# A change to a kernel

A Trainium2 kernel in Tile for eight cores. Each change is traced through the code before it is run; then its result is given, and at the end why.

## The inputs

From the reference program:

~~~python
kernel_name = 'mk_adaln_ffn_d1_seqx_r4_5651e8'
_drawn_inputs = setup_float32
def setup_float32(seed: int=0):
    np.random.seed(seed)
    _w = jnp.asarray
    def _rec_inputs():
        import jax
        import jax.numpy as jnp
        _rk = jax.random.key(0)
        x = 7.22e-05 + 1 * jax.random.normal(jax.random.fold_in(_rk, 1), (8, 512, 256), jnp.float32)
        _lenS = 512 - jax.random.randint(jax.random.fold_in(_rk, 7), (8,), 0, max(1, 512 // 4) + 1, jnp.int32)
        _lenS2 = 512 - jax.random.randint(jax.random.fold_in(_rk, 8), (8,), 0, max(1, 512 // 4) + 1, jnp.int32)
        cond_2048 = 0.997298 + 0.498944 * jax.random.normal(jax.random.fold_in(_rk, 11), (8, 512), jnp.float32)
        return (x, cond_2048)
    x, cond_2048 = _rec_inputs()
    def _L0_cond_setup():
        import jax, jax.numpy as jnp
        import numpy as np
        EPS_IN = 1e-05
        EPS_DM = 1e-08
        def _dcoef(weight, style):
            return jax.lax.rsqrt(jnp.einsum('oi,bi->bo', jnp.square(weight), jnp.square(style)) + EPS_DM)
        key = jax.random.key(0)
        ks = jax.random.split(key, 7)
        B, S, H = (8, 256, 256)
        lim = 1.0 / np.sqrt(H)
        u = lambda k, shp: jax.random.uniform(k, shp, jnp.float32, -lim, lim)
        return {'x': jax.random.normal(ks[0], (B, S, H), jnp.float32), 'q_weight': u(ks[1], (H, H)), 'k_weight': u(ks[2], (H, H)), 'v_weight': u(ks[3], (H, H)), 'w_weight': u(ks[4], (H, H)), 'u_weight': u(ks[5], (H, H)), 'styles': jax.random.normal(ks[6], (B, 2 * H), jnp.float32) * 0.5 + 1.0, 'num_heads': 16}
    _L0_cond_all = _L0_cond_setup()
    _L0_cond_in = {k: v for k, v in _L0_cond_all.items() if k in ('q_weight', 'k_weight', 'v_weight', 'w_weight', 'u_weight')}
    del _L0_cond_all
    def _L0_ffn_setup():
        import jax, jax.numpy as jnp
        import numpy as np
        INT8_MAX = 127.0
        def _absmax_scale(x, axes):
            amax = jnp.max(jnp.abs(x), axis=axes, keepdims=True)
            return jnp.maximum(amax, 1e-12) / INT8_MAX
        key = jax.random.key(0)
        k1, k2 = jax.random.split(key)
        lhs = jax.random.normal(k1, (4, 2048, 256), dtype=jnp.float32)
        rhs = jax.random.normal(k2, (256, 256), dtype=jnp.float32)
        return {'lhs': lhs, 'rhs': rhs}
    _L0_ffn_all = _L0_ffn_setup()
    _L0_ffn_in = {k: v for k, v in _L0_ffn_all.items() if k in ('rhs',)}
    del _L0_ffn_all
    return {'x': x, 'cond_2048': cond_2048, 'L0_cond_q_weight': _L0_cond_in['q_weight'], 'L0_cond_k_weight': _L0_cond_in['k_weight'], 'L0_cond_v_weight': _L0_cond_in['v_weight'], 'L0_cond_w_weight': _L0_cond_in['w_weight'], 'L0_cond_u_weight': _L0_cond_in['u_weight'], 'L0_ffn_rhs': _L0_ffn_in['rhs']}
def setup_float32(seed=0):
    import zlib
    import numpy as np
    out = dict(_drawn_inputs(seed))
    spreads = {}
    factors = {}
    for name, (base, spread) in spreads.items():
        noise = np.random.default_rng([zlib.crc32(name.encode()), seed]).standard_normal(out[name].shape)
        drawn = base * np.exp(spread * noise) if base else spread * noise
        out[name] = jnp.asarray(drawn.astype(out[name].dtype))
    for name, factor in factors.items():
        out[name] = (out[name] * factor).astype(out[name].dtype)
    return out
def setup_inputs():
    return {k: jnp.asarray(v).astype(jnp.bfloat16) for k, v in setup_float32(0).items()}
~~~

## The kernel

This version passes the check below.

~~~python
from concourse import bass, mybir
from concourse.libnrt import (
    PhysicalAddress,
    get_dma_mask_from_physical,
    logical_to_physical_core_id,
)
BF = mybir.dt.bfloat16
F16 = mybir.dt.float16
F32 = mybir.dt.float32
I32 = mybir.dt.int32
ACT = mybir.ActivationFunctionType
ALU = mybir.AluOpType
AX = mybir.AxisListType
ENG = mybir.EngineType
GROUP = [list(range(8))]
SAFE = 64.0
def input_shard_spec():
    ranks = ("core_a", "core_b", "hbm")
    return {"x": (ranks, None, None), "cond_2048": (ranks, None)}
def _core0_of(arm):
    first = arm.logical - arm.logical % 8
    return logical_to_physical_core_id(first, arm.node_id_4, trn_type="TRN2")
def kernel(tc, ins, outs):
    nc = tc.nc
    V, S, T, G = nc.vector, nc.scalar, nc.tensor, nc.gpsimd
    x_in, cond = ins["x"], ins["cond_2048"]
    out = outs[0]
    with (
        tc.sbuf_pool(name="sb", bufs=1) as sb,
        tc.tile_pool(name="work", bufs=2) as wk,
        tc.tile_pool(name="ps", bufs=2, space=bass.MemoryType.PSUM) as ps,
    ):
        every = sb.tile([128, 8, 4, 256], BF, name="every")
        o_all = sb.tile([128, 4, 256], BF, name="o_all")
        with tc.collective(replica_groups=GROUP, shared_outs=[every[:]], sems=4) as cc:
            with tc.manual_schedule():
                _compute(tc, ins, sb, wk, ps, o_all)
            _deliver(tc, cc, every, o_all, out)
def _deliver(tc, cc, every, o_all, out):
    nc = tc.nc
    out_v = out.rearrange("r (p j) n -> p r j n", j=4)
    for arm in tc.SwitchCoreId([ENG.Pool, ENG.SP], n=256):
        rank = arm.logical % 8
        dst = _core0_of(arm)
        for j in range(4):
            recv = cc.sems[j]
            if rank == 0:
                if j == 0:
                    cc.wait_entry_barrier(synchronizes=[every[:]])
                nc.sync.dma_start(out=out_v[:, 0, j, :], in_=o_all[:, j, :])
                inc = 0
                for r in range(1, 8):
                    src = logical_to_physical_core_id(arm.logical + r, arm.node_id_4, trn_type="TRN2")
                    inc += bin(get_dma_mask_from_physical(src, dst)).count("1")
                cc.wait_inc(recv, inc, acquire=[every[:, :, j, :]])
                nc.sync.dma_start(out=out_v[:, 1:8, j, :], in_=every[:, 1:8, j, :])
            else:
                pa = PhysicalAddress.from_phys(dst, node_id=arm.node_id_4)
                cc.remote_dma(
                    every[:, rank, j, :], o_all[:, j, :], remote_sem=recv, pid=pa.pnc,
                    routing_id=pa.rid, dma_engine_mask=get_dma_mask_from_physical(int(arm) % 128, dst),
                )
def _compute(tc, ins, sb, wk, ps, o_all):
    nc = tc.nc
    V, S, T, G = nc.vector, nc.scalar, nc.tensor, nc.gpsimd
    x_in, cond = ins["x"], ins["cond_2048"]
    def bank(shape, dt, name, tag="m"):
        return ps.tile(shape, dt, name=name, tag=tag, bufs={"s": 3, "pvsm": 1, "m": 1}[tag])
    x = sb.tile([128, 4, 256], BF, name="x")
    sB = sb.tile([128, 512], BF, name="sB")
    x_v = x_in[0].rearrange("(p j) h -> p j h", j=4)
    w = {n: sb.tile([128, 2, 256], BF, name="w_" + n) for n in "qkvwu"}
    rhs = sb.tile([128, 2, 256], BF, name="rhs")
    def load_w(eng, n):
        eng.dma_start(out=w[n][:], in_=ins["L0_cond_%s_weight" % n].rearrange("(c p) h -> p c h", p=128))
    nc.sync.dma_start(out=x[:, 0:2, :], in_=x_v[:, 0:2, :])
    nc.scalar.dma_start(out=sB[:], in_=cond[0, :].partition_broadcast(128))
    load_w(nc.scalar, "q")
    load_w(nc.sync, "k")
    nc.sync.dma_start(out=x[:, 2:4, :], in_=x_v[:, 2:4, :])
    for n in "vwu":
        load_w(nc.sync, n)
    nc.sync.dma_start(out=rhs[:], in_=ins["L0_ffn_rhs"].rearrange("(c p) n -> p c n", p=128))
    S.preload_act_table_set("natural_log_exp_and_others")
    zero = sb.tile([128, 512], BF, name="zero")
    V.memset(zero[:], 0.0)
    ident = sb.tile([128, 128], BF, name="ident")
    G.affine_select(
        out=ident[:], in_=zero[:, 0:128], compare_op=ALU.not_equal, fill=1.0, base=0,
        pattern=[[-1, 128]], channel_multiplier=1,
    )
    ones = sb.tile([128, 2, 32], BF, name="ones")
    V.memset(ones[:], 0.0)
    V.memset(ones[:, 0, 0:16], 1.0)
    V.memset(ones[:, 1, 16:32], 1.0)
    e5 = sb.tile([128, 1], F32, name="e5")
    V.memset(e5[:], 1e-5)
    e8 = sb.tile([128, 1], F32, name="e8")
    V.memset(e8[:], 1e-8)
    wqk = sb.tile([128, 2, 2, 512], BF, name="wqk")
    wqk2 = sb.tile([128, 2, 2, 512], BF, name="wqk2")
    vaug = sb.tile([128, 4, 512], BF, name="vaug")
    V.memset(wqk[:], 0.0)
    G.memset(wqk2[:], 0.0)
    kone = sb.tile([128, 1], F32, name="kone")
    V.memset(kone[:], 0.0)
    blk = sb.tile([128, 32], BF, name="blk")
    V.memset(blk[:], 1.0)
    G.memset(vaug[:], 0.0)
    identh = sb.tile([128, 128], F16, name="identh")
    onerow = sb.tile([128, 128], F32, name="onerow")
    def late_constants():
        for j in range(4):
            G.affine_select(
                out=kone[:], in_=kone[:], compare_op=ALU.not_equal, fill=1.0,
                base=-(32 * j + 16), pattern=[[0, 1]], channel_multiplier=1,
            )
        G.affine_select(out=blk[:], in_=blk[:], compare_op=ALU.is_ge, fill=0.0, base=0, pattern=[[-32, 32]], channel_multiplier=1)
        G.affine_select(out=blk[:], in_=blk[:], compare_op=ALU.is_ge, fill=0.0, base=15, pattern=[[32, 32]], channel_multiplier=-1)
        G.tensor_copy(identh[:], ident[:])
        G.memset(onerow[:], 1.0)
    late_constants()
    def spin(n, cols=512):
        wp = bank([128, 512], F32, "wp", "pvsm")
        for _ in range(n):
            T.matmul(wp[:, 0:cols], zero[:, 0:128], zero[:, 0:cols])
    spin(7)
    scol_p = bank([128, 4], F32, "scol_p")
    for i in range(4):
        T.matmul(scol_p[:, i : i + 1], sB[0:1, i * 128 : (i + 1) * 128], ones[0:1, 0, 0:1])
    scol = sb.tile([128, 4], F32, name="scol")
    scol2 = sb.tile([128, 2], BF, name="scol2")
    S.copy(scol[:], scol_p[:])
    S.activation(scol2[:], scol_p[:, 0:2], ACT.Square)
    xs = sb.tile([128, 4, 256], BF, name="xs")
    st = sb.tile([128, 4, 6], F32, name="st")
    mv = sb.tile([128, 4, 2], F32, name="mv")
    rstd = sb.tile([128, 4], F32, name="rstd")
    xn = sb.tile([128, 4, 256], BF, name="xn")
    xT = sb.tile([128, 2, 512], BF, name="xT")
    def stats(j):
        V.tensor_tensor(xs[:, j, :], x[:, j, :], sB[:, 0:256], ALU.mult)
        V.bn_stats(st[:, j, :], xs[:, j, :])
    def aggregate(h):
        for j in (2 * h, 2 * h + 1):
            V.bn_aggr(mv[:, j, :], st[:, j, :])
    def root(h):
        s = slice(2 * h, 2 * h + 2)
        S.activation(rstd[:, s], mv[:, s, 1], ACT.Ln, bias=e5[:])
        S.activation(rstd[:, s], rstd[:, s], ACT.Exp, scale=-0.5)
    def scale_x(j):
        V.tensor_scalar(xn[:, j, :], xs[:, j, :], mv[:, j, 0:1], rstd[:, j : j + 1], ALU.subtract, ALU.mult)
    stats(0)
    stats(1)
    aggregate(0)
    def spread(ap, e):
        return ap.rearrange("p c (o j e d) -> p (c o) j e d", o=2, j=4, e=2)[:, :, :, e, :]
    def slots(ap, e):
        return ap.rearrange("p c (o e j s) -> p (c o) e j s", o=2, e=2, j=4)[:, :, e, :, 0:16]
    def flip_w(src, name, tag="m"):
        p_ = bank([128, 2, 256], BF, name, tag)
        for oc in range(2):
            for c in range(2):
                T.transpose(p_[:, c, oc * 128 : (oc + 1) * 128], src[:, oc, c * 128 : (c + 1) * 128], ident[:])
        return p_
    wt = {}
    for i, nm in ((1, "k"), (0, "q")):
        wt[i] = flip_w(w[nm], "wqk_p", "s")
    dqk = sb.tile([128, 4, 2], F32, name="dqk")
    def demod_qk(gs):
        d_p = bank([128, 4, 2], F32, "d_p")
        for g in gs:
            for i in range(2):
                for c in range(2):
                    T.matmul(
                        d_p[:, g, i : i + 1], wqk2[:, i, c, g * 128 : (g + 1) * 128],
                        scol2[:, c : c + 1], start=(c == 0), stop=(c == 1),
                    )
        gs = slice(gs[0], gs[-1] + 1)
        return d_p[:, gs, :], dqk[:, gs, :]
    def copy_q(e):
        S.copy(slots(wqk[:, 0], e), spread(wt[0][:], e))
    def square_q(e):
        S.activation(slots(wqk2[:, 0], e), spread(wt[0][:], e), ACT.Square)
    def square_k(e):
        V.tensor_tensor(slots(wqk2[:, 1], e), slots(wqk[:, 1], e), slots(wqk[:, 1], e), ALU.mult)
    for e in range(2):
        V.tensor_copy(slots(wqk[:, 1], e), spread(wt[1][:], e))
    root(0)
    scale_x(0)
    scale_x(1)
    copy_q(0)
    square_q(0)
    copy_q(1)
    square_k(0)
    square_k(1)
    spin(4, 256)
    xt_p = bank([128, 2, 1024], BF, "xt_p", "s")
    for i in range(2):
        for c in range(2):
            T.transpose(xt_p[:, c, i * 128 : (i + 1) * 128], xn[:, i, c * 128 : (c + 1) * 128], ident[:])
    d0, dq0 = demod_qk([0])
    S.activation(dq0, d0, ACT.Ln, bias=e8[:])
    V.tensor_copy(xT[:, 0, 0:256], xt_p[:, 0, 0:256])
    S.copy(xT[:, 1, 0:256], xt_p[:, 1, 0:256])
    S.activation(dq0, dq0, ACT.Exp, scale=-0.5)
    square_q(1)
    spin(4, 256)
    stats(2)
    qkT = sb.tile([128, 2, 4, 512], BF, name="qkT")
    qT, kT = qkT[:, 0], qkT[:, 1]
    def project(g, h, tag="m"):
        ts = slice(h * 256, h * 256 + 256)
        p_ = bank([128, 2, 256], F32, "qk_p", tag)
        for i in range(2):
            for c in range(2):
                T.matmul(p_[:, i, :], wqk[:, i, c, g * 128 : (g + 1) * 128], xT[:, c, ts], start=(c == 0), stop=(c == 1))
        V.tensor_tensor(qkT[:, :, g, ts], p_[:], dqk[:, g, :].unsqueeze(2).to_broadcast([128, 2, 256]), ALU.mult)
    def project_first():
        ts = slice(0, 256)
        for i in (1, 0):
            p_ = bank([128, 256], F32, "qk_p", "s")
            for c in range(2):
                T.matmul(p_[:], wqk[:, i, c, 0:128], xT[:, c, ts], start=(c == 0), stop=(c == 1))
            if i:
                V.tensor_scalar(kT[:, 0, ts], p_[:], dqk[:, 0, 1:2], None, ALU.mult)
            else:
                S.activation(qT[:, 0, ts], p_[:], ACT.Copy, scale=dqk[:, 0, 0:1])
    wvT = sb.tile([128, 2, 256], BF, name="wvT")
    def project_v(h, tag="m"):
        v_p = bank([128, 2, 256], F32, "v_p", tag)
        for k2 in range(2):
            for c in range(2):
                kt = h * 2 + k2
                T.matmul(v_p[:, k2, :], xT[:, c, kt * 128 : (kt + 1) * 128], wvT[:, c, :], start=(c == 0), stop=(c == 1))
        for e in range(2):
            src = v_p[:].rearrange("p c (o j e d) -> p (c o) j e d", o=2, j=4, e=2)[:, :, :, e, :]
            dst = vaug[:, h * 2 : h * 2 + 2, :].rearrange("p c (o e j s) -> p (c o) e j s", o=2, e=2, j=4)
            V.tensor_copy(dst[:, :, e, :, e * 16 : e * 16 + 16], src)
    def score(s_ap, u, j, kt):
        oc, q0, nq, e = u[:4]
        r = slice(32 * j, 32 * j + 32)
        T.matmul(s_ap, kT[r, oc * 2 + e, kt * 128 : (kt + 1) * 128], qT[r, oc * 2 + e, q0 : q0 + nq])
    def qk(us):
        nq, kts = us[0][2], us[0][4]
        tiles = [bank([128, 2, len(kts), nq], F32, "s_p", "s") for _ in us]
        fill(us, tiles)
        return tiles
    def fill(us, tiles):
        for k, kt in enumerate(us[0][4]):
            for u, s_p in zip(us, tiles):
                for j2 in range(2):
                    score(s_p[:, j2, k, :], u, u[5] * 2 + j2, kt)
    def expo(s_p, u):
        pt = wk.tile([128, 2, len(u[4]), u[2]], BF, name="pt", bufs=10)
        S.activation(pt[:], s_p[:], ACT.Exp, scale=0.25)
        return pt
    acc = {}
    def weigh(u, pts, pvsm=None):
        oc, q0, nq, e, kts, _ = u
        if pvsm is None:
            if (oc, q0) not in acc:
                acc[oc, q0] = bank([128, 2, nq], F32, "pvsm", "pvsm")
            pvsm = acc[oc, q0]
        for k, kt in enumerate(kts):
            first, last = e == 0 and kt == 0, e == 1 and kt == 3
            for part in range(2):
                for j in range(4):
                    r = slice(32 * j, 32 * j + 32)
                    c0 = (oc * 2 + e) * 128 + 32 * j
                    lhs = ones[:, e, :] if part else vaug[:, kt, c0 : c0 + 32]
                    T.matmul(
                        pvsm[r, part, :], lhs, pts[j // 2][:, j % 2, k, :], start=first and part == 0, stop=last,
                        tile_position=(0, 32 * j), skip_group_check=True,
                    )
    def keep(u, n):
        pvsm = acc[u[0], u[1]]
        for _ in range(n):
            for j in range(4):
                T.matmul(
                    pvsm[32 * j : 32 * j + 32, 1, :], ones[:, 0, :], zero[:, 0 : u[2]], start=False, stop=False,
                    tile_position=(0, 32 * j), skip_group_check=True,
                )
    ats = {}
    rec = {}
    def unload(oc, q0):
        pvsm = acc.pop((oc, q0))
        nq = pvsm.shape[2]
        rec[oc, q0] = sb.tile([128, 2, nq], F32, name="r%d_%d" % (oc, q0))
        V.tensor_copy(rec[oc, q0][:], pvsm[:])
    def invert(oc, q0, lo):
        r_ = rec[oc, q0][:, 1, lo : lo + 128]
        V.reciprocal(r_, r_)
    def normalise(oc, q0):
        r_ = rec[oc, q0]
        at = sb.tile([128, r_.shape[2]], BF, name="at%d_%d" % (oc, q0))
        V.scalar_tensor_tensor(at[:], r_[:, 0, :], cvec[:, oc : oc + 1], r_[:, 1, :], ALU.mult, ALU.mult)
        ats[oc, q0] = at
    def normalise_last(oc, q0):
        pvsm = acc.pop((oc, q0))
        r_ = sb.tile([128, 128], F32, name="rl")
        at = sb.tile([128, 128], BF, name="at%d_%d" % (oc, q0))
        S.activation(r_[:], pvsm[:, 1, :], ACT.Ln)
        S.activation(r_[:], r_[:], ACT.Exp, scale=-1.0)
        V.scalar_tensor_tensor(at[:], pvsm[:, 0, :], cvec[:, oc : oc + 1], r_[:], ALU.mult, ALU.mult)
        ats[oc, q0] = at
    d2 = sb.tile([128, 6], F32, name="d2")
    cvec = sb.tile([128, 2], F32, name="cvec")
    wvT2 = sb.tile([128, 2, 256], BF, name="wvT2")
    wsc = {n: sb.tile([128, 2, 256], BF, name="wsc" + n) for n in "wu"}
    wwT = sb.tile([128, 2, 256], BF, name="wwT")
    wuT = sb.tile([128, 2, 256], BF, name="wuT")
    M = sb.tile([128, 2, 256], BF, name="M")
    ws = {}
    def square_v():
        V.tensor_tensor(wvT2[:], wvT[:], wvT[:], ALU.mult)
    def style_w(n):
        ws[n] = sb.tile([128, 2, 256], F32, name="ws" + n)
        for oc in range(2):
            G.tensor_tensor(ws[n][:, oc, :], w[n][:, oc, :], sB[:, 256:512], ALU.mult)
    def sum_w(n, i):
        for oc in range(2):
            junk = wk.tile([128, 256], BF, name="junk")
            V.scalar_tensor_tensor(
                junk[:], ws[n][:, oc, :], 1.0, ws[n][:, oc, :], ALU.mult, ALU.mult,
                accum_out=d2[:, i + oc : i + oc + 1],
            )
    def demod_v():
        dv_p = bank([128, 2], F32, "dv_p")
        for oc in range(2):
            for c in range(2):
                T.matmul(dv_p[:, oc : oc + 1], wvT2[:, c, oc * 128 : (oc + 1) * 128], scol2[:, c : c + 1], start=(c == 0), stop=(c == 1))
        V.tensor_copy(d2[:, 0:2], dv_p[:])
    def demod():
        S.activation(d2[:], d2[:], ACT.Ln, bias=e8[:])
        S.activation(d2[:], d2[:], ACT.Exp, scale=-0.5)
    def scale_w():
        V.tensor_tensor(cvec[:], d2[:, 0:2], scol[:, 2:4], ALU.mult)
        for i, n in ((2, "w"), (4, "u")):
            for oc in range(2):
                V.tensor_scalar(wsc[n][:, oc, :], w[n][:, oc, :], d2[:, i + oc : i + oc + 1], None, ALU.mult)
    def flip_u():
        p_ = flip_w(wsc["u"], "wut_p")
        for c in range(2):
            V.tensor_scalar(wuT[:, c, :], p_[:, c, :], cvec[:, c : c + 1], None, ALU.mult)
    def flip_ww():
        p_ = flip_w(wsc["w"], "wwt_p")
        V.tensor_copy(wwT[:], p_[:])
    def merge():
        m_p = bank([128, 2, 256], F32, "m_p")
        for hc in range(2):
            for c in range(2):
                T.matmul(m_p[:, hc, :], w["v"][:, c, hc * 128 : (hc + 1) * 128], wuT[:, c, :], start=(c == 0), stop=(c == 1))
        V.tensor_copy(M[:], m_p[:])
    ramax = sb.tile([128, 2], F32, name="ramax")
    rsc = sb.tile([128, 2], F32, name="rsc")
    rinv = sb.tile([128, 2], F32, name="rinv")
    rq = sb.tile([128, 2, 256], F16, name="rq")
    rqT = sb.tile([128, 2, 256], BF, name="rqT")
    dg = sb.tile([128, 2, 128], F32, name="dg")
    rrow = sb.tile([128, 256], F32, name="rrow")
    def rhs_a():
        p_ = bank([128, 2, 256], BF, "rt_p")
        for kc in range(2):
            for c in range(2):
                T.transpose(p_[:, c, kc * 128 : (kc + 1) * 128], rhs[:, kc, c * 128 : (c + 1) * 128], ident[:])
        V.tensor_reduce(ramax[:], p_[:], AX.X, ALU.max, apply_absolute_value=True)
        V.tensor_scalar(rsc[:], ramax[:], 1e-12, 1.0 / 127.0, ALU.max, ALU.mult)
        V.reciprocal(rinv[:], rsc[:])
        for c in range(2):
            V.tensor_scalar(rq[:, c, :], p_[:, c, :], rinv[:, c : c + 1], 1536.0, ALU.mult, ALU.add)
        for c in range(2):
            G.tensor_scalar(dg[:, c, :], ident[:], rsc[:, c : c + 1], None, ALU.mult)
    def rhs_b():
        p_ = bank([128, 2, 256], F16, "r2_p")
        for c in range(2):
            for kc in range(2):
                T.transpose(p_[:, kc, c * 128 : (c + 1) * 128], rq[:, c, kc * 128 : (kc + 1) * 128], identh[:])
        V.tensor_scalar(rqT[:], p_[:], 1536.0, None, ALU.subtract)
    def rhs_c():
        rr_p = bank([128, 256], F32, "rr_p")
        for c in range(2):
            T.matmul(rr_p[:, c * 128 : (c + 1) * 128], onerow[:], dg[:, c, :])
        V.tensor_copy(rrow[:], rr_p[:])
    qsq = sb.tile([128, 4, 512], BF, name="qsq")
    ksq = sb.tile([128, 4, 512], BF, name="ksq")
    nmx = sb.tile([128, 2], F32, name="nmx")
    npr = sb.tile([128, 1], F32, name="npr")
    bad = sb.tile([128, 1], BF, name="bad")
    cnt = sb.tile([1, 1], I32, name="cnt")
    def square(g0, h, eng=G):
        ts, gs = slice(h * 256, h * 256 + 256), slice(g0, g0 + 2)
        for src, dst in ((qT, qsq), (kT, ksq)):
            eng.tensor_tensor(dst[:, gs, ts], src[:, gs, ts], src[:, gs, ts], ALU.mult)
    def norms(i):
        p_ = bank([128, 512], F32, "nrm")
        for g in range(4):
            T.matmul(p_[32 * g : 32 * g + 32, :], blk[:], (qsq, ksq)[i][:, g, :], tile_position=(0, 32 * g), skip_group_check=True)
        V.tensor_reduce(nmx[:, i : i + 1], p_[:], AX.X, ALU.max)
    def norms_test():
        V.tensor_tensor(npr[:], nmx[:, 0:1], nmx[:, 1:2], ALU.mult)
        V.tensor_scalar(bad[:], npr[:], (4.0 * SAFE) ** 2, None, ALU.is_gt)
    def norms_count():
        p_ = bank([1, 1], F32, "nc_p")
        T.matmul(p_[:], bad[:], ones[:, 0, 0:1])
        V.tensor_copy(cnt[:], p_[:])
    def shifted(redo, pre):
        V.tensor_scalar(kT, kT, kone[:], None, ALU.add)
        for g in range(4):
            for qt in range(4):
                mx = wk.tile([128, 4, 32], F32, name="mx")
                V.memset(mx[:], 0.0)
                for j in range(4):
                    r = slice(32 * j, 32 * j + 32)
                    p_ = bank([128, 512], F32, "mx_p")
                    T.matmul(p_[:], qT[r, g, qt * 128 : (qt + 1) * 128], kT[r, g, :])
                    V.tensor_reduce(mx[:, j, 16:17], p_[:], AX.X, ALU.max)
                mxb = wk.tile([128, 128], BF, name="mxb")
                V.tensor_scalar(mxb[:], mx[:].rearrange("p j s -> p (j s)"), -1.0, None, ALU.mult)
                t_p = bank([128, 128], BF, "mt_p")
                T.transpose(t_p[:], mxb[:], ident[:])
                qs = qT[:, g, qt * 128 : (qt + 1) * 128]
                V.tensor_tensor(qs, qs, t_p[:], ALU.add)
        held = acc[redo[-1]]
        for oc, q0 in redo:
            for e in range(2):
                for kts in ((0, 1), (2, 3)):
                    pts = []
                    u = (oc, q0, 256, e, kts, 0)
                    for jj in range(2):
                        pt = wk.tile([128, 2, 2, 256], BF, name="pt", bufs=10)
                        for j2 in range(2):
                            s_p = bank([128, 2, 256], F32, "s1_p")
                            for k, kt in enumerate(kts):
                                score(s_p[:, k, :], u, jj * 2 + j2, kt)
                            S.activation(pt[:, j2], s_p[:], ACT.Exp, scale=0.25)
                        pts.append(pt)
                    weigh(u, pts, held)
            if (oc, q0) in rec:
                V.tensor_copy(rec[oc, q0][:], held[:])
                for lo in (0, 128):
                    invert(oc, q0, lo)
        fill(*pre)
    tl = {}
    c1536 = sb.tile([128, 1], F32, name="c1536")
    G.memset(c1536[:], 1536.0)
    def tail_y(j, late=False):
        y_p = bank([128, 256], F32, "y_p", "s" if late else "m")
        for c in range(2):
            T.matmul(y_p[:], xT[:, c, j * 128 : (j + 1) * 128], M[:, c, :], start=(c == 0), stop=False)
        return y_p
    def tail_a(j, late=False, y_p=None):
        if y_p is None:
            y_p = tail_y(j)
        q0, lo = (0, j * 128) if j < 2 else (j * 128, 0)
        for oc in range(2):
            T.matmul(y_p[:], ats[oc, q0][:, lo : lo + 128], wwT[:, oc, :], start=False, stop=(oc == 1))
        am = wk.tile([128, 1], F32, name="am")
        V.tensor_reduce(am[:], y_p[:], AX.X, ALU.max, apply_absolute_value=True)
        ls = wk.tile([128, 1], F32, name="ls")
        V.tensor_scalar(ls[:], am[:], 1e-12, 1.0 / 127.0, ALU.max, ALU.mult)
        li = wk.tile([128, 1], F32, name="li")
        V.reciprocal(li[:], ls[:])
        yq = wk.tile([128, 256], F16, name="yq")
        if late:
            S.activation(yq[:], y_p[:], ACT.Identity, scale=li[:], bias=c1536[:])
        else:
            V.tensor_scalar(yq[:], y_p[:], li[:], 1536.0, ALU.mult, ALU.add)
        tl[j] = ls, yq
    def tail_b(j, late=False):
        ls, yq = tl[j]
        t_p = bank([128, 2, 128], F16, "t_p")
        for c in range(2):
            T.transpose(t_p[:, c, :], yq[:, c * 128 : (c + 1) * 128], identh[:])
        yT = wk.tile([128, 2, 128], BF, name="yT")
        V.tensor_scalar(yT[:], t_p[:], 1536.0, None, ALU.subtract)
        tl[j] = ls, yT
    def tail_c(j, late=False):
        ls, yT = tl[j]
        f_p = bank([128, 256], F32, "f_p", "s" if late else "m")
        for c in range(2):
            T.matmul(f_p[:], yT[:, c, :], rqT[:, c, :], start=(c == 0), stop=(c == 1))
        f_s = wk.tile([128, 256], F32, name="f_s")
        V.scalar_tensor_tensor(f_s[:], f_p[:], ls[:], rrow[:], ALU.mult, ALU.mult)
        V.tensor_tensor(o_all[:, j, :], f_s[:], x[:, j, :], ALU.add)
    groups = []
    for oc in range(2):
        for kts in ((0, 1), (2, 3)):
            groups += [[(oc, 0, 256, e, kts, jj) for jj in range(2)] for e in range(2)]
    for q0 in (256, 384):
        for oc in range(2):
            groups += [[(oc, q0, 128, e, (0, 1, 2, 3), jj) for jj in range(2)] for e in range(2)]
    n = len(groups)
    def flip_x23():
        p_ = bank([128, 2, 256], BF, "xt_p")
        for i in range(2):
            for c in range(2):
                T.transpose(p_[:, c, i * 128 : (i + 1) * 128], xn[:, 2 + i, c * 128 : (c + 1) * 128], ident[:])
        V.tensor_copy(xT[:, :, 256:512], p_[:])
    def flip_v():
        p_ = flip_w(w["v"], "wvt_p", "s")
        wv_p.append(p_)
    wv_p = []
    project_first()
    dr, dqr = demod_qk([1, 2, 3])
    S.activation(dqr, dr, ACT.Ln, bias=e8[:])
    S.activation(dqr, dqr, ACT.Exp, scale=-0.5)
    stats(3)
    aggregate(1)
    root(1)
    flip_v()
    tiles = {0: qk(groups[0])}
    project(1, 0)
    V.tensor_copy(wvT[:], wv_p[0][:])
    scale_x(2)
    scale_x(3)
    spin(4, 256)
    flip_x23()
    spin(2, 256)
    def L(f, *a):
        return lambda: f(*a)
    ahead = {
        0: [L(project, 0, 1)],
        1: [L(project, 1, 1)],
        2: [L(project, 3, 0)],
        3: [L(project_v, 1)],
        4: [demod_v],
        5: [L(norms, 0)],
        6: [rhs_b],
        7: [rhs_c],
        8: [flip_u],
        9: [merge],
        10: [L(tail_a, 0)],
        11: [L(tail_b, 0)],
        12: [L(tail_a, 1)],
        13: [L(tail_b, 1)],
        14: [L(tail_a, 2)],
        15: [L(tail_b, 2)],
    }
    behind = {
        0: [L(spin, 2, 256), L(project_v, 0, "pvsm"), L(square, 0, 0), square_v],
        1: [L(project, 2, 0, "pvsm")],
        2: [L(project, 2, 1, "pvsm"), L(square, 2, 0), L(square, 0, 1)],
        3: [L(project, 3, 1), L(style_w, "w"), L(style_w, "u"), L(square, 2, 1, V)],
        4: [rhs_a],
        5: [L(norms, 1), norms_test],
        6: [norms_count, L(sum_w, "w", 2), L(sum_w, "u", 4), L(invert, 0, 0, 0)],
        7: [demod, scale_w, L(invert, 0, 0, 128)],
        8: [flip_ww, L(invert, 1, 0, 0), L(normalise, 0, 0)],
        9: [L(invert, 1, 0, 128), L(normalise, 1, 0)],
        10: [L(invert, 0, 256, 0), L(normalise, 0, 256)],
        11: [L(tail_c, 0)],
        12: [L(invert, 1, 256, 0), L(normalise, 1, 256)],
        13: [L(tail_c, 1)],
        14: [L(invert, 0, 384, 0), L(normalise, 0, 384)],
        15: [L(tail_c, 2)],
    }
    sums = {0: [], 1: [], 2: [], 3: [0], 4: [1, 2], 5: [3], 6: [4, 5], 7: [6], 8: []}
    free = {5: (0, 0), 8: (1, 0), 10: (0, 256), 12: (1, 256), 14: (0, 384)}
    pts = {}
    for p in range(n):
        if p == 8:
            weigh(groups[7][0], pts.pop(7))
            flag = nc.values_load(cnt[0:1, 0:1], engines=(ENG.PE, ENG.Activation, ENG.DVE), min_val=0, max_val=128)
            with tc.If(flag > 0, preferred_fallthrough_block=False):
                shifted([(0, 0), (1, 0)], (groups[8], tiles[8]))
        ta, tb = tiles.pop(p)
        pa = expo(ta, groups[p][0])
        if p + 1 < n:
            tiles[p + 1] = qk(groups[p + 1])
        pts[p] = pa, expo(tb, groups[p][1])
        if p == 8:
            unload(*free[8])
        for f in ahead.get(p, []):
            f()
        for g in sums.get(p, [p - 1]):
            if g in pts:
                weigh(groups[g][0], pts.pop(g))
                keep(groups[g][0], 2 * 256 // groups[g][0][2])
        if p in free and p != 8:
            unload(*free[p])
        for f in behind.get(p, []):
            f()
    y3 = tail_y(3, True)
    weigh(groups[n - 1][0], pts.pop(n - 1))
    normalise_last(1, 384)
    tail_a(3, True, y3)
    tail_b(3, True)
    tail_c(3, True)
~~~

## The check

Each version is built for the chip and then run in the instruction-level simulator with its race detector on. The run must end, and the outputs must be finite and agree with the reference within bounds. A version can fail by a data race, a semaphore race, a deadlock, NaN or inf, wrong values, a read of memory that it has not written, or a refusal by the build. The simulator fills memory that was never written with NaN and refuses most reads of bytes that still belong to an earlier tile. Tile gives a tile its slot at its first write; tiles of one tag take their slots in the order in which the code first writes them, while other ready work may be reordered; a deadlock over slots is found when the kernel is built.

## Change 1, to the kernel above

~~~diff
--- before.py
+++ after.py
@@ -99,14 +99,14 @@
     V.memset(e8[:], 1e-8)
     wqk = sb.tile([128, 2, 2, 512], BF, name="wqk")
     wqk2 = sb.tile([128, 2, 2, 512], BF, name="wqk2")
-    vaug = sb.tile([128, 4, 512], BF, name="vaug")
+    vaug = sb.tile([128, 4, 16, 32], BF, name="vaug")
     V.memset(wqk[:], 0.0)
     G.memset(wqk2[:], 0.0)
     kone = sb.tile([128, 1], F32, name="kone")
     V.memset(kone[:], 0.0)
     blk = sb.tile([128, 32], BF, name="blk")
     V.memset(blk[:], 1.0)
-    G.memset(vaug[:], 0.0)
+    G.memset(vaug[:], 1.0)
     identh = sb.tile([128, 128], F16, name="identh")
     onerow = sb.tile([128, 128], F32, name="onerow")
     def late_constants():
@@ -233,10 +233,7 @@
             for c in range(2):
                 kt = h * 2 + k2
                 T.matmul(v_p[:, k2, :], xT[:, c, kt * 128 : (kt + 1) * 128], wvT[:, c, :], start=(c == 0), stop=(c == 1))
-        for e in range(2):
-            src = v_p[:].rearrange("p c (o j e d) -> p (c o) j e d", o=2, j=4, e=2)[:, :, :, e, :]
-            dst = vaug[:, h * 2 : h * 2 + 2, :].rearrange("p c (o e j s) -> p (c o) e j s", o=2, e=2, j=4)
-            V.tensor_copy(dst[:, :, e, :, e * 16 : e * 16 + 16], src)
+        V.tensor_copy(vaug[:, h * 2 : h * 2 + 2, :, 0:16], v_p[:].rearrange("p c (n d) -> p c n d", n=16))
     def score(s_ap, u, j, kt):
         oc, q0, nq, e = u[:4]
         r = slice(32 * j, 32 * j + 32)
@@ -252,58 +249,43 @@
                 for j2 in range(2):
                     score(s_p[:, j2, k, :], u, u[5] * 2 + j2, kt)
     def expo(s_p, u):
-        pt = wk.tile([128, 2, len(u[4]), u[2]], BF, name="pt", bufs=10)
+        pt = wk.tile([128, 2, len(u[4]), u[2]], BF, name="pt", bufs=12)
         S.activation(pt[:], s_p[:], ACT.Exp, scale=0.25)
         return pt
     acc = {}
-    def weigh(u, pts, pvsm=None):
-        oc, q0, nq, e, kts, _ = u
-        if pvsm is None:
+    def weigh(u, pt, held=None):
+        oc, q0, nq, e, kts, jj = u
+        if held is None:
             if (oc, q0) not in acc:
-                acc[oc, q0] = bank([128, 2, nq], F32, "pvsm", "pvsm")
-            pvsm = acc[oc, q0]
-        for k, kt in enumerate(kts):
-            first, last = e == 0 and kt == 0, e == 1 and kt == 3
-            for part in range(2):
-                for j in range(4):
-                    r = slice(32 * j, 32 * j + 32)
-                    c0 = (oc * 2 + e) * 128 + 32 * j
-                    lhs = ones[:, e, :] if part else vaug[:, kt, c0 : c0 + 32]
+                acc[oc, q0] = bank([128, nq // 128, 8, 32], F32, "pvsm", "pvsm")
+            held = acc[oc, q0]
+        for j2 in range(2):
+            hd = 2 * (jj * 2 + j2) + e
+            for k, kt in enumerate(kts):
+                for t in range(nq // 128):
                     T.matmul(
-                        pvsm[r, part, :], lhs, pts[j // 2][:, j % 2, k, :], start=first and part == 0, stop=last,
-                        tile_position=(0, 32 * j), skip_group_check=True,
+                        held[:, t, hd, :], pt[:, j2, k, t * 128 : (t + 1) * 128], vaug[:, kt, oc * 8 + hd, :],
+                        start=(jj == 0 and j2 == 0 and e == 0 and kt == 0 and t == 0),
+                        stop=(kt == 3), skip_group_check=True,
                     )
-    def keep(u, n):
-        pvsm = acc[u[0], u[1]]
-        for _ in range(n):
-            for j in range(4):
-                T.matmul(
-                    pvsm[32 * j : 32 * j + 32, 1, :], ones[:, 0, :], zero[:, 0 : u[2]], start=False, stop=False,
-                    tile_position=(0, 32 * j), skip_group_check=True,
-                )
-    ats = {}
-    rec = {}
-    def unload(oc, q0):
-        pvsm = acc.pop((oc, q0))
-        nq = pvsm.shape[2]
-        rec[oc, q0] = sb.tile([128, 2, nq], F32, name="r%d_%d" % (oc, q0))
-        V.tensor_copy(rec[oc, q0][:], pvsm[:])
-    def invert(oc, q0, lo):
-        r_ = rec[oc, q0][:, 1, lo : lo + 128]
-        V.reciprocal(r_, r_)
-    def normalise(oc, q0):
-        r_ = rec[oc, q0]
-        at = sb.tile([128, r_.shape[2]], BF, name="at%d_%d" % (oc, q0))
-        V.scalar_tensor_tensor(at[:], r_[:, 0, :], cvec[:, oc : oc + 1], r_[:, 1, :], ALU.mult, ALU.mult)
-        ats[oc, q0] = at
-    def normalise_last(oc, q0):
-        pvsm = acc.pop((oc, q0))
-        r_ = sb.tile([128, 128], F32, name="rl")
-        at = sb.tile([128, 128], BF, name="at%d_%d" % (oc, q0))
-        S.activation(r_[:], pvsm[:, 1, :], ACT.Ln)
-        S.activation(r_[:], r_[:], ACT.Exp, scale=-1.0)
-        V.scalar_tensor_tensor(at[:], pvsm[:, 0, :], cvec[:, oc : oc + 1], r_[:], ALU.mult, ALU.mult)
-        ats[oc, q0] = at
+    at = sb.tile([128, 4, 256], BF, name="at")
+    atT = sb.tile([128, 2, 512], BF, name="atT")
+    def finish(oc, q0, held=None):
+        if held is None:
+            held = acc.pop((oc, q0))
+        nt = held.shape[1]
+        rec = wk.tile([128, nt, 8], F32, name="rec")
+        V.reciprocal(rec[:], held[:, :, :, 16])
+        V.tensor_tensor(
+            at[:, q0 // 128 : q0 // 128 + nt, oc * 128 : (oc + 1) * 128].rearrange("p t (n d) -> p t n d", n=8),
+            held[:, :, :, 0:16], rec[:].unsqueeze(3).to_broadcast([128, nt, 8, 16]), ALU.mult,
+        )
+    def flip_at(ts, ocs=(0, 1)):
+        p_ = bank([128, len(ocs), len(ts) * 128], BF, "at_p")
+        for i, oc in enumerate(ocs):
+            for k, t in enumerate(ts):
+                T.transpose(p_[:, i, k * 128 : (k + 1) * 128], at[:, t, oc * 128 : (oc + 1) * 128], ident[:])
+        V.tensor_copy(atT[:, ocs[0] : ocs[-1] + 1, ts[0] * 128 : ts[-1] * 128 + 128], p_[:])
     d2 = sb.tile([128, 6], F32, name="d2")
     cvec = sb.tile([128, 2], F32, name="cvec")
     wvT2 = sb.tile([128, 2, 256], BF, name="wvT2")
@@ -345,7 +327,8 @@
             V.tensor_scalar(wuT[:, c, :], p_[:, c, :], cvec[:, c : c + 1], None, ALU.mult)
     def flip_ww():
         p_ = flip_w(wsc["w"], "wwt_p")
-        V.tensor_copy(wwT[:], p_[:])
+        for c in range(2):
+            V.tensor_scalar(wwT[:, c, :], p_[:, c, :], cvec[:, c : c + 1], None, ALU.mult)
     def merge():
         m_p = bank([128, 2, 256], F32, "m_p")
         for hc in range(2):
@@ -404,7 +387,7 @@
         p_ = bank([1, 1], F32, "nc_p")
         T.matmul(p_[:], bad[:], ones[:, 0, 0:1])
         V.tensor_copy(cnt[:], p_[:])
-    def shifted(redo, pre):
+    def shifted(redo, pend, pre):
         V.tensor_scalar(kT, kT, kone[:], None, ALU.add)
         for g in range(4):
             for qt in range(4):
@@ -421,25 +404,24 @@
                 T.transpose(t_p[:], mxb[:], ident[:])
                 qs = qT[:, g, qt * 128 : (qt + 1) * 128]
                 V.tensor_tensor(qs, qs, t_p[:], ALU.add)
-        held = acc[redo[-1]]
-        for oc, q0 in redo:
-            for e in range(2):
-                for kts in ((0, 1), (2, 3)):
-                    pts = []
-                    u = (oc, q0, 256, e, kts, 0)
-                    for jj in range(2):
-                        pt = wk.tile([128, 2, 2, 256], BF, name="pt", bufs=10)
-                        for j2 in range(2):
-                            s_p = bank([128, 2, 256], F32, "s1_p")
-                            for k, kt in enumerate(kts):
-                                score(s_p[:, k, :], u, jj * 2 + j2, kt)
-                            S.activation(pt[:, j2], s_p[:], ACT.Exp, scale=0.25)
-                        pts.append(pt)
-                    weigh(u, pts, held)
-            if (oc, q0) in rec:
-                V.tensor_copy(rec[oc, q0][:], held[:])
-                for lo in (0, 128):
-                    invert(oc, q0, lo)
+        def again(us, pts=None):
+            out = []
+            for i, u in enumerate(us):
+                pt = pts[i] if pts else wk.tile([128, 2, 2, 256], BF, name="pt", bufs=12)
+                for j2 in range(2):
+                    s_p = bank([128, 2, 256], F32, "s1_p")
+                    for k, kt in enumerate(u[4]):
+                        score(s_p[:, k, :], u, u[5] * 2 + j2, kt)
+                    S.activation(pt[:, j2], s_p[:], ACT.Exp, scale=0.25)
+                out.append(pt)
+            return out
+        held = acc[1, 0]
+        for i, us in enumerate(redo):
+            for u, pt in zip(us, again(us)):
+                weigh(u, pt, held)
+            if i == 3:
+                finish(0, 0, held)
+        again(*pend)
         fill(*pre)
     tl = {}
     c1536 = sb.tile([128, 1], F32, name="c1536")
@@ -449,12 +431,13 @@
         for c in range(2):
             T.matmul(y_p[:], xT[:, c, j * 128 : (j + 1) * 128], M[:, c, :], start=(c == 0), stop=False)
         return y_p
-    def tail_a(j, late=False, y_p=None):
+    def tail_a(j, late=False, y_p=None, ocs=(0, 1)):
         if y_p is None:
             y_p = tail_y(j)
-        q0, lo = (0, j * 128) if j < 2 else (j * 128, 0)
-        for oc in range(2):
-            T.matmul(y_p[:], ats[oc, q0][:, lo : lo + 128], wwT[:, oc, :], start=False, stop=(oc == 1))
+        for oc in ocs:
+            T.matmul(y_p[:], atT[:, oc, j * 128 : (j + 1) * 128], wwT[:, oc, :], start=False, stop=(oc == 1))
+        if ocs[-1] == 0:
+            return
         am = wk.tile([128, 1], F32, name="am")
         V.tensor_reduce(am[:], y_p[:], AX.X, ALU.max, apply_absolute_value=True)
         ls = wk.tile([128, 1], F32, name="ls")
@@ -522,68 +505,66 @@
     ahead = {
         0: [L(project, 0, 1)],
         1: [L(project, 1, 1)],
-        2: [L(project, 3, 0)],
-        3: [L(project_v, 1)],
-        4: [demod_v],
+        2: [L(project_v, 1)],
+        3: [L(project, 2, 1)],
+        4: [L(project, 3, 1)],
         5: [L(norms, 0)],
-        6: [rhs_b],
-        7: [rhs_c],
-        8: [flip_u],
+        6: [norms_count],
+        7: [demod_v],
+        8: [scale_w, flip_u],
         9: [merge],
-        10: [L(tail_a, 0)],
-        11: [L(tail_b, 0)],
-        12: [L(tail_a, 1)],
-        13: [L(tail_b, 1)],
+        10: [rhs_c],
+        11: [L(tail_a, 0)],
+        12: [L(tail_b, 0)],
+        13: [L(tail_c, 0), L(flip_at, [2])],
         14: [L(tail_a, 2)],
         15: [L(tail_b, 2)],
     }
     behind = {
-        0: [L(spin, 2, 256), L(project_v, 0, "pvsm"), L(square, 0, 0), square_v],
+        0: [L(project_v, 0, "pvsm"), L(square, 0, 0), square_v, L(style_w, "w"), L(style_w, "u")],
         1: [L(project, 2, 0, "pvsm")],
-        2: [L(project, 2, 1, "pvsm"), L(square, 2, 0), L(square, 0, 1)],
-        3: [L(project, 3, 1), L(style_w, "w"), L(style_w, "u"), L(square, 2, 1, V)],
-        4: [rhs_a],
+        2: [L(project, 3, 0, "pvsm"), L(square, 0, 1)],
+        3: [L(square, 2, 0)],
+        4: [L(square, 2, 1, V)],
         5: [L(norms, 1), norms_test],
-        6: [norms_count, L(sum_w, "w", 2), L(sum_w, "u", 4), L(invert, 0, 0, 0)],
-        7: [demod, scale_w, L(invert, 0, 0, 128)],
-        8: [flip_ww, L(invert, 1, 0, 0), L(normalise, 0, 0)],
-        9: [L(invert, 1, 0, 128), L(normalise, 1, 0)],
-        10: [L(invert, 0, 256, 0), L(normalise, 0, 256)],
-        11: [L(tail_c, 0)],
-        12: [L(invert, 1, 256, 0), L(normalise, 1, 256)],
-        13: [L(tail_c, 1)],
-        14: [L(invert, 0, 384, 0), L(normalise, 0, 384)],
+        6: [rhs_a, L(sum_w, "w", 2)],
+        7: [rhs_b, L(sum_w, "u", 4), demod],
+        8: [flip_ww],
+        9: [L(flip_at, [0, 1])],
+        12: [L(tail_a, 1)],
+        13: [L(tail_b, 1)],
+        14: [L(tail_c, 1)],
         15: [L(tail_c, 2)],
     }
-    sums = {0: [], 1: [], 2: [], 3: [0], 4: [1, 2], 5: [3], 6: [4, 5], 7: [6], 8: []}
-    free = {5: (0, 0), 8: (1, 0), 10: (0, 256), 12: (1, 256), 14: (0, 384)}
+    sums = {0: [], 1: [], 2: [], 3: [0, 1], 4: [2, 3]}
+    done = {3: (0, 0), 7: (1, 0), 9: (0, 256), 11: (1, 256), 13: (0, 384), 15: (1, 384)}
     pts = {}
     for p in range(n):
         if p == 8:
-            weigh(groups[7][0], pts.pop(7))
             flag = nc.values_load(cnt[0:1, 0:1], engines=(ENG.PE, ENG.Activation, ENG.DVE), min_val=0, max_val=128)
             with tc.If(flag > 0, preferred_fallthrough_block=False):
-                shifted([(0, 0), (1, 0)], (groups[8], tiles[8]))
+                shifted(groups[0:7], (groups[7], pts[7]), (groups[8], tiles[8]))
         ta, tb = tiles.pop(p)
         pa = expo(ta, groups[p][0])
         if p + 1 < n:
             tiles[p + 1] = qk(groups[p + 1])
         pts[p] = pa, expo(tb, groups[p][1])
-        if p == 8:
-            unload(*free[8])
         for f in ahead.get(p, []):
             f()
         for g in sums.get(p, [p - 1]):
-            if g in pts:
-                weigh(groups[g][0], pts.pop(g))
-                keep(groups[g][0], 2 * 256 // groups[g][0][2])
-        if p in free and p != 8:
-            unload(*free[p])
+            for u, pt in zip(groups[g], pts.pop(g)):
+                weigh(u, pt)
+            if g in done:
+                finish(*done[g])
         for f in behind.get(p, []):
             f()
     y3 = tail_y(3, True)
-    weigh(groups[n - 1][0], pts.pop(n - 1))
-    normalise_last(1, 384)
-    tail_a(3, True, y3)
+    flip_at([3], (0,))
+    tail_a(3, True, y3, (0,))
+    for u, pt in zip(groups[n - 1], pts.pop(n - 1)):
+        weigh(u, pt)
+    finish(*done[n - 1])
+    flip_at([3], (1,))
+    tail_a(3, True, y3, (1,))
     tail_b(3, True)
     tail_c(3, True)
~~~

### Trace

1. Hunks, in order.
 - `vaug` becomes `[128, 4, 16, 32]` BF (same bytes), filled with 1.0 by GpSimd instead of 0.0.
 - `project_v` makes one copy into `vaug[:, h*2:h*2+2, :, 0:16]`.
 - `pt` goes from 10 to 12 slots. `weigh` swaps operands, and its tile is `[128, nq//128, 8, 32]` F32 on tag `pvsm`.
 - `keep`, `unload`, `invert`, `normalise`, `normalise_last` are removed. `finish` and `flip_at` are new, with tiles `at`, `atT`, `rec`.
 - `flip_ww` scales by `cvec`.
 - `shifted` takes `pend` and redoes groups.
 - `tail_a` takes `ocs` and reads `atT`.
 - `ahead`, `behind`, `sums` change, `done` replaces `free`, and the ending is rewritten.

2. `vaug` layout. A column of `v_p` is o·128 + j·32 + e·16 + d, so `(n d)` with n=16 gives n = 8o + 2j + e. `weigh` reads `vaug[:, kt, oc * 8 + hd, :]` with `hd = 2 * (jj * 2 + j2) + e`, and j = 2jj + j2, so the indices agree. Columns 16..31 stay 1.0. The GpSimd memset precedes the copy in program order and overlaps its bytes, so the dependency is tracked.

3. The matmul. Stationary `pt[:, j2, k, t*128:(t+1)*128]` is 128 keys by 128 queries; moving is 128 keys by 32. The output is 128 queries by 32, F32. The tile is 2·8·32·4 = 2048 bytes for nq=256, exactly one bank, and 1024 for nq=128. Both operands are BF in SBUF and legal.

4. Does a single `start` suffice for sixteen column blocks in one bank? Group 0 (e=0, kts (0,1)), jj=0, j2=0, kt=0, t=0 has start true. The Trainium skill's PSUM page says such a matmul clears the bits of the whole 2 KiB bank over the quadrants written, here all four. Next is t=1, start false: bits clear, so it overwrites. kt=1 at t=0 finds the bit set and adds. Group 1 (e=1) first touches the odd `hd` blocks, whose bits are clear, and overwrites. Group 2 (e=0, kts (2,3)) has kt≠0, so no start, and it adds. Group 4 starts oc=1 with e=0, kt=0. Groups 8, 10, 12, 14 each contain kt=0 at e=0, jj=0. Exactly one start comes first in every accumulator, and blocks are disjoint in columns over all partitions.

5. `finish`. `held[:, :, :, 16]` is the sum of exponentials, always written by the matmuls. `rec` is F32. The multiply has one PSUM input (`held[..., 0:16]`) and one SBUF input, so the one-PSUM-tensor limit holds. Free dims are nt, 8, 16: three, the same rank as `square_k`'s operands. The feature written is oc·128 + n·16 + d with n=2j+e, that is 32j+16e+d, the order of rows in the old `at`.

6. Is `cvec` applied once and on the right axis? `wwT` after `flip_w` has the input feature of chunk c on partitions. The old code multiplied attention rows of chunk oc by `cvec[:, oc]`. Now `wwT[:, c, :]` takes `cvec[:, c]`. `flip_ww` runs behind 8, and `scale_w`, which writes `cvec`, is ahead 8. The contraction pairs `atT[:, oc]` with `wwT[:, oc]`, so the product is unchanged.

7. Projections before scores (`qk(groups[p + 1])` comes before `ahead[p]`).
 - tiles[1] at p=0 needs project(1,0), before the loop.
 - tiles[2] at p=1 needs (0,1), ahead 0. tiles[3] at p=2 needs (1,1), ahead 1.
 - tiles[4] at p=3 needs (2,0), behind 1. tiles[5] at p=4 needs (3,0), behind 2.
 - tiles[6] at p=5 needs (2,1), ahead 3. tiles[7] at p=6 needs (3,1), ahead 4.

 V halves: project_v(0) behind 0 and (1) ahead 2. Groups 0,1 are weighed at p=3 and 2,3 at p=4. Nothing is read unwritten.

8. Norm guard and demodulation. square(0,0) is at 0, (0,1) at 2, (2,0) at 3 after project(3,0), (2,1) at 4 after project(3,1). Then come norms(0) ahead 5, norms(1) and `norms_test` behind 5, `norms_count` ahead 6, and `values_load` at p=8. d2[:,0:2] comes from `demod_v` ahead 7, [2:4] from `sum_w` behind 6, [4:6] behind 7, then `demod`. `rhs_a` 6, `rhs_b` 7, `rhs_c` 10 all precede `tail_c(0)` at 13. `merge` at 9 follows `flip_u` at 8.

9. `pvsm` has one slot. Writers in order: project_v(0), project(2,0), project(3,0), then acc(0,0) at p=3. finish(0,0) is at p=4 with `done[3]`. acc(1,0) begins at p=5, finished at p=8 by `done[7]`. acc(0,256) runs p=9..10, (1,256) p=11..12, (0,384) p=13..14, (1,384) from p=15 to after the loop. Each tile's last reader precedes the next writer in program order, so no cycle forms here.

10. Tags `m`, `s` and `work`. Every `m` tile is read before the next `m` tile is created; `tail_a` makes `y_p` with no `flip_at` between it and its reads, and `y3` sits on `s`. On `s`, expo(ta) precedes two new tiles, so at most three are live. `ls` and `yq`: index 0 ends at 13 or earlier, index 2 begins at 14 while `ls` of 1 is live, giving at most two. `pt`: at p=3 groups 0..3 hold 8 of 12.

11. Inside the `If`, `pts[7]` stays live while fourteen `pt` tiles are made. Would a strict rotation over 12 slots come back to the live pair? Slots come from a free pool, and each redone pair is released after its `weigh`, so inside the `If` two pending tiles and one or two pairs are live at a time; here 12 likely suffice.

12. Values in `shifted`. `redo` is groups 0..6. After index 3, `finish(0, 0, held)` reads, then group 4 restarts the bank. Group 7's `pt` tiles are rewritten by `again(*pend)` and weighed after the `If`. `held` is `acc[1, 0]`, present since p=5. Only PE, Activation and DVE work is inside, matching `engines=`.

13. `flip_at`. `[0,1]` behind 9 needs finish(0,0) and (1,0), done at 4 and 8. `[2]` ahead 13 needs (0,256) and (1,256), done at 10 and 12. `[3],(0,)` after the loop needs (0,384), done at 14; `[3],(1,)` follows finish(1,384). Transposes are BF to BF. A `[128,1,128]` copy matches `atT[:, 0:1, 384:512]`.

14. The split `tail_a(3)`. `ocs=(0,)` adds with stop false and returns; `ocs=(1,)` adds with stop true, then reads. `y3` got its start in `tail_y`. No other matmul touches that `s` slot between.

15. Removed `keep` and `spin` calls fed only zeros or an unread tile. SBUF changes are a few KiB: `pt` +4, `at`/`atT` +4, old `rec` tiles removed.

16. Weighing: no fault stands. The riskiest access is `held[:, t, hd, :]` accumulating under one start; the `start=(jj == 0 and j2 == 0 and e == 0 and kt == 0 and t == 0)` line, with group order, closes it. The remaining doubt is slot handling around the `If`. The forecast is a pass.

Verdict before the run: it passes the check (chance of passing: 86 in 100).

### Result

The version passed the check.

## Why change 1 passed

A near version read memory that it had not written, or went out of bounds:

~~~text
concourse.bass_interp.WorkerFailure: Worker process crashed during simulation: 1 (exit code 1), 2 (exit code 1), 3 (exit code 1), 4 (exit code 1), 5 (exit code 1), 6 (exit code 1), 7 (exit code 1), 8 (exit code 1)
Worker 1 raised RuntimeError: Attempt to read data for sbuf tensor cvec_253 (id: 42) accessed memory that's uninitialized
(The other workers' errors are in this exception's `raised`, and on stderr.)
~~~

From that version to this one:

~~~diff
--- before.py
+++ after.py
@@ -512,5 +512,5 @@
         6: [norms_count],
         7: [demod_v],
-        8: [flip_u],
+        8: [scale_w, flip_u],
         9: [merge],
         10: [rhs_c],
@@ -530,5 +530,5 @@
         6: [rhs_a, L(sum_w, "w", 2)],
         7: [rhs_b, L(sum_w, "u", 4), demod],
-        8: [scale_w, flip_ww],
+        8: [flip_ww],
         9: [L(flip_at, [0, 1])],
         12: [L(tail_a, 1)],
~~~

It holds because every reader of `cvec` and `wsc` follows `scale_w` in the traced order. The easiest place to break was step 8 of the schedule, where the change moves `scale_w` out of `behind[7]`. `flip_u` reads both `wsc["u"]` and `cvec[:, c : c + 1]`, and both are written only by `scale_w`.

The loop runs all of `ahead[p]` before `behind[p]`, with the weighing between. So `8: [scale_w, flip_u],` puts the writes first. `demod` in `behind[7]`, after `demod_v` and both `sum_w` calls, has already filled `d2`.

The near version had `8: [flip_u],` ahead and `8: [scale_w, flip_ww],` behind. There `flip_u` is traced before any write of its two sources, so its reads get no dependency on the writes of `scale_w`. Its message, "sbuf tensor cvec_253 ... accessed memory that's uninitialized", names one of them; that the reader was `flip_u`'s `V.tensor_scalar` is likely, since the message does not name the instruction. The rule comes from the message and from the order in the code.

The kernel before the change was protected by `scale_w` in `behind[7]`, one trip earlier.

The other large risk, one start for a whole accumulator bank, is closed by the `start=(jj == 0 and j2 == 0 and e == 0 and kt == 0 and t == 0)` line, under the Trainium skill's PSUM rule that a first matmul clears the whole bank's bits.

On a chip. No chip run of this version is shown, and a pass in the simulator leaves that open.

The trace in hindsight. Step 4 carried the forecast and is sound: one start per accumulator. Step 6 placed `scale_w` at ahead 8 but set it only against `flip_ww`; step 8 stated "`merge` at 9 follows `flip_u` at 8" and did not ask who writes `cvec` and `wsc["u"]` before `flip_u`, which is the place where the near version failed.

Step 9 is false in "Writers in order: project_v(0), project(2,0), project(3,0)": the `wp` tiles of the `spin` calls before the loop are written first on that tag. They have no reader, so the conclusion stands.

The pass settles step 16's doubt about slots around the `If` as far as the build goes; no print shows whether the branch was taken, so the values of `shifted` are not run as far as is known.

To carry over. When work is moved between lists that run at different points of one loop trip, check for each moved writer that all its readers in that trip, not just the one beside it, come later in the traced order.
